# A change to a kernel

A Trainium2 kernel in raw Bass. Each change is traced through the code before it is run; then its result is given, and at the end why.

## The inputs

From the reference program:

~~~python
kernel_name = 'mk_perceiver_d1_seqx_r8_a4fb94'
~~~

The reference program's inputs, by name, type and shape:

~~~text
x: float32 [4, 128, 128]
ctx_1024: float32 [4, 2048, 128]
mask_1x1xSxS2_ff0: float32 [1, 1, 128, 2048]
L0_xattn_Wq: float32 [128, 128]
L0_xattn_bq: float32 [128]
L0_xattn_Wk: float32 [128, 128]
L0_xattn_bk: float32 [128]
L0_xattn_Wv: float32 [128, 128]
L0_xattn_bv: float32 [128]
L0_xattn_Wo: float32 [128, 128]
L0_xattn_bo: float32 [128]
L0_attn_W_in: float32 [128, 128]
L0_attn_W_out: float32 [128, 128]
L0_attn_Wp: float32 [384, 128]
L0_attn_bp: float32 [384]
L0_attn_alpha_log: float32 [128]
L0_attn_delta_bias: float32 [128]
L0_attn_log_gamma: float32 []
L0_ffn_w1: float32 [512, 128]
L0_ffn_b1: float32 [512]
L0_ffn_w2: float32 [128, 512]
L0_ffn_b2: float32 [128]
~~~

## The kernel

This version passes the check below. Parts that the changes do not touch are left out, as marked.

~~~python
import concourse.bass as bass
from concourse import mybir
from contextlib import ExitStack
import math
# ... lines 5 to 10 stand in the diff
P = 128
HEAD_COLS = 9
SQUARINGS = 24
SQ_PERIOD = 4
TINY = 1e-36
LN_EPS = 1e-5
EPS = 1e-12
EPS_A = 1e-4
TWO_ONES = 1.0019378662109375
def perceiver_block(nc, x, ctx_in, mask, Wq, bq, Wk, bk, Wv, bv, Wo, bo, W_in, W_out, Wp, bp,
                    alpha_log, delta_bias, log_gamma, w1, b1, w2, b2, ident_in, gather_in, head_rows_in, out):
    B, T, D = x.shape
    KEYS = ctx_in.shape[1]
    HEADS = 16
    HD = D // HEADS
    PAIRS = HEADS // 2
    CHUNKS = KEYS // 512
    KT = KEYS // P
    HID = w1.shape[0]
    HB = HID // P
# ... lines 31 to 33 left out
    ALL_CHUNKS = B * CHUNKS
    EARLY = CHUNKS
    FIRST = 2 * CHUNKS
    CTX_SLOTS = 6
# ... lines 38 to 47 left out
    HALF_ROWS = 64
    LOADS = 16 * 4
    BK, BQ, BV, ALPHA, DBIAS, BP0, B1_0, VECS = 0, 1, 2, 3, 4, 5, 8, 12
    ctx = ExitStack()
    with ctx:
# ... lines 53 to 58 left out
        ident = sb("ident", [P, P])
# ... lines 60 to 64 left out
        w_nat = sb("w_nat", [P, 6, D])
        w1_nat = sb("w1_nat", [P, HB, D])
        w2_nat = sb("w2_nat", [P, HID])
        kvT = sb("kvT", [P, 3, D])
        wT = sb("wT", [P, 6, D])
        W_IN, W_OUT, W_O, W_P = 0, 1, 2, 3
        w1T = sb("w1T", [P, HB, P])
        w2T = sb("w2T", [P, HB, D])
        vec_nat = sb("vec_nat", [VECS, P])
        vec = sb("vec", [P, VECS])
# ... lines 75 to 89 left out
        ctx_buf = sb("ctx_buf", [P, CTX_SLOTS, 4, D])
        ctxT = sb("ctxT", [P, EARLY, 512])
        k_parts = sb("k_parts", [P, 3, B * KEYS], BF16)
# ... lines 93 to 95 left out
        k_rows = sb("k_rows", [P, 4, KEYS], BF16)
# ... lines 97 to 106 left out
        mask_sb = sb("mask_sb", [P, KEYS])
# ... lines 108 to 111 left out
        power = sb("power", [P, 2, 2, P])
        sq_junk = sb("sq_junk", [P, 2, P])
        fro = sb("fro", [P, 2])
        fro_inv = sb("fro_inv", [P, 2])
        ray = sb("ray", [P, 4])
        norm_inv = sb("norm_inv", [P, 2])
        ray_all = sb("ray_all", [P, 4])
        sv = sb("sv", [P, 12])
# ... lines 120 to 125 stand in the diff
         ) = (gates[:, i, :] for i in range(18))
        STATE = q32[:, :]
        q_dram = nc.dram_tensor("q_rows_dram", (PAIRS, 2, HALF_ROWS, TOK), BF16, kind="Internal").ap()
        k_dram = nc.dram_tensor("k_parts_dram", (B, D, PARTS, KEYS), BF16, kind="Internal").ap()
        ld = {n: sem("ld_" + n) for n in ("ident", "x", "x_rest", "wk", "wq", "wv", "vec_qk", "vec", "ssm", "w", "mlp",
                                          "mask", "rows")}
        ctx_loaded = [sem(f"ctx_loaded{c}") for c in range(CTX_SLOTS)]
        ctx_turned = sem("ctx_turned")
        ctxT_ready = sem("ctxT_ready")
        k_done = sem("k_done")
        v_done = sem("v_done")
# ... lines 137 to 142 left out
        pow_ready = sem("pow_ready")
# ... lines 144 to 159 left out
        v_half_ready = sem("v_half_ready")
# ... lines 161 to 168 left out
        def once(name):
            return sems[name] if name in sems else sem(name)
        def wait(eng, s, value):
            if isinstance(value, int) and value <= 0:
                return
            eng.wait_ge(s, value)
# ... lines 175 to 181 left out
        def cols(h):
            return slice(HALF * h, HALF * h + HALF)
        block = ctx.enter_context(nc.Block())
        def store_k(eng, n):
            b, c = divmod(n, CHUNKS)
            eng.dma_start(k_dram[b, :, :, 512 * c:512 * c + 512], k_parts[:, :, 512 * n:512 * n + 512]
                          ).then_inc(k_stored[b % 2] if b else k_first[c], 16)
        def load_half_pair(eng, i, h, keys, loaded):
            b, p = divmod(i, PAIRS)
            at, first = HALF_ROWS * h, 16 * p + HD * h
            n = keys.stop - keys.start
            triples = k_dram[b, first:first + HD, :, keys].rearrange("r i n -> (r i) n")
            eng.dma_start(k_rows[at:at + 2 * TRIPLE, i % 4, keys],
                          triples.unsqueeze(1).broadcast_to((TRIPLE, 2, n))).then_inc(loaded, 16)
            eng.dma_start(k_rows[at + 2 * TRIPLE:at + ROWS, i % 4, keys], k_dram[b, first:first + HD, 0, keys]
                          ).then_inc(loaded, 16)
        all_keys = slice(0, KEYS)
        first_tokens, rest_tokens = slice(0, T), slice(T, TOK)
# ... lines 200 to 205 left out
            else:
                eng.dma_start(rows[:, 2 * TRIPLE:ROWS, tok], q_parts[:, part, tok]).then_inc(once("q_stored"), 16)
        def load_q(eng, tok, s):
            batches = slice(tok.start // T, tok.stop // T)
            for h in range(2):
                at = HALF_ROWS * h
                eng.dma_start(q_all[at:at + ROWS, :, batches, :].rearrange("r p b t -> r p (b t)"),
                              q_dram[:, h, 0:ROWS, tok].rearrange("p m t -> m p t")).then_inc(s, 16)
# ... lines 214 to 220 stand in the diff
            load_ctx(0)
            sp.dma_start(w_kv[:, 0, :], Wk).then_inc(ld["wk"], 16)
            for n in range(1, EARLY):
                load_ctx(n)
            sp.dma_start(w_kv[:, 1, :], Wv).then_inc(ld["wv"], 16)
            sp.dma_start(mask_sb[:, :], mask.rearrange("a b q k -> (a b q) k")).then_inc(ld["mask"], 16)
            for n in range(EARLY, CTX_SLOTS):
                load_ctx(n)
            def load_pair(i):
# ... lines 230 to 235 stand in the diff
            store_chunk(0)
            for n in range(CTX_SLOTS, FIRST):
                load_ctx(n)
            for n in range(1, EARLY):
                store_chunk(n)
            sp.wait_ge(once("k_ones_ready"), 1)
            for half in range(2):
                for c in range(2 * half, 2 * half + 2):
                    sp.wait_ge(k_first[c], 16)
                load_half_pair(sp, 0, 0, slice(KEYS // 2 * half, KEYS // 2 * half + KEYS // 2), first_heads[half])
            for i in range(1, 4):
                load_half_pair(sp, i, 0, all_keys, k_rows_loaded[i])
            for n in range(FIRST, FIRST + 4):
                load_ctx(n)
            sp.dma_start(w1_nat[:, :, :], w1.rearrange("(a p) d -> p a d", p=P)).then_inc(ld["mlp"], 16)
            sp.dma_start(w2_nat[:, :], w2).then_inc(ld["mlp"], 16)
            sp.dma_start(w_nat[:, W_IN, :], W_in).then_inc(ld["ssm"], 16)
            sp.dma_start(w_nat[:, W_OUT, :], W_out).then_inc(ld["ssm"], 16)
            store_chunk(EARLY)
            for i in range(4, ALL_PAIRS):
                if i % PAIRS == 0:
                    sp.wait_ge(k_stored[i // PAIRS % 2], 16 * CHUNKS * (2 if i // PAIRS == 3 else 1))
                load_pair(i)
                if i == 5:
                    sp.wait_ge(once("q_parts_ready"), 2)
                    for part in range(PARTS):
                        store_q(sp, part, rest_tokens)
                elif i == 6:
                    sp.wait_ge(once("q_stored"), 16 * 6)
                    load_q(sp, rest_tokens, once("q_loaded"))
                if i < PAIRS - 1:
                    store_chunk(i + 1)
                elif i % 2 == 0 and FIRST + (i - PAIRS) // 2 < ALL_CHUNKS:
# ... lines 269 to 274 stand in the diff
                        sp.dma_start(vec_nat[at:at + n, :], v.rearrange("(a p) -> a p", p=P)).then_inc(ld["vec"], 16)
                    sp.dma_start(w_nat[:, W_O, :], Wo).then_inc(ld["w"], 16)
                    sp.dma_start(w_nat[:, W_P:W_P + 3, :], Wp.rearrange("(a p) d -> p a d", p=P)).then_inc(ld["w"], 16)
            for h in range(2):
                sp.wait_ge(once("out_ready"), h + 1)
                sp.dma_start(out[2 * h:2 * h + 2, :, :].rearrange("b t d -> t b d"), xn[:, 2 * h:2 * h + 2, :]
                             ).then_inc(stored, 16)
            sp.wait_ge(stored, 32)
        @block.tensor
        def _(pe):
# ... lines 285 to 289 left out
            pe.wait_ge(ld["ident"], 16)
            def turn(dst, src):
                return pe.transpose(dst, src, ident[:, :])
            def turn_ctx(bank, n):
                pe.wait_ge(ctx_loaded[n % CTX_SLOTS], 16 * (n // CTX_SLOTS) + 16)
                for j in range(4):
                    t = turn(ps[:, bank, P * j:P * j + P], ctx_buf[:, n % CTX_SLOTS, j, :])
                t.then_inc(ctx_turned, 1)
            def project_k(bank, n):
                pe.wait_ge(ctxT_ready, n + 1)
                pe.matmul(ps[:, bank, :], kvT[:, 0, :], ctxT[:, n % EARLY, :], start=True, stop=True
                          ).then_inc(k_done, 1)
            def project_v(bank, n):
                for j in range(4):
                    t = pe.matmul(ps[:, bank, P * j:P * j + P], ctxT[:, n % EARLY, P * j:P * j + P], kvT[:, 1, :],
                                  start=True, stop=True)
                t.then_inc(v_done, 1)
            def turn_xn(bank, first, n):
                for i in range(first, first + n):
                    t = turn(ps[:, bank, P * i:P * i + P], xn[:, i, :])
                t.then_inc(once("xn_turned"), 1)
            turn_ctx(0, 0)
            pe.wait_ge(ld["wk"], 16)
            turn(ps[:, 2, 0:P], w_kv[:, 0, :])
            pe.wait_ge(ld["vec_qk"], 32)
            pe.transpose(ps[:, 2, 3 * P:3 * P + 2], vec_nat[0:2, :], ident[0:2, 0:2]).then_inc(once("kqv_turned"), 1)
            turn_ctx(1, 1)
            pe.wait_ge(once("kT_ready"), 1)
            project_k(4, 0)
            pe.wait_ge(ld["wq"], 16)
            turn(ps[:, 2, P:2 * P], w_kv[:, 2, :]).then_inc(once("kqv_turned"), 1)
            pe.wait_ge(once("xn_ready"), 1)
            turn_xn(3, 0, 1)
            turn_ctx(0, 2)
            project_k(5, 1)
            pe.wait_ge(once("qT_ready"), 2)
            pe.matmul(ps[:, 2, 0:P], kvT[:, 2, :], xnT[:, 0:T], start=True, stop=True).then_inc(once("q_done"), 1)
            turn_ctx(1, 3)
            pe.wait_ge(r1_ready, 1)
            project_k(4, 2)
            pe.wait_ge(ld["wv"], 16)
            turn(ps[:, 3, P:2 * P], w_kv[:, 1, :]).then_inc(once("kqv_turned"), 1)
# ... lines 332 to 337 left out
            turn_ctx(4, 4)
# ... lines 339 to 344 left out
            pe.wait_ge(ctxT_ready, 5)
            turn_ctx(4, 5)
            pe.wait_ge(once("ones_ready"), 2)
            pe.wait_ge(once("mask_abs_ready"), 2)
            for half in range(2):
                t = pe.matmul(ps[0:1, 0, 0:1], mask_abs[:, half:half + 1], ones[:, 0:1], start=half == 0,
                              stop=half == 1)
# ... lines 352 to 357 left out
            def mask_query(bank, c):
                pe.matmul(ps[:, bank, :], ident[:, :], mask_sb[:, 512 * c:512 * c + 512].rearrange(
                    "q (p j) -> q j p", j=4), start=True, stop=False)
            def mask_key(dst, c, j, first):
                keys = mask_sb[:, 512 * c:512 * c + 512].rearrange("q (p j) -> q j p", j=4)
                pe.matmul(dst, keys[:, j, :], ident[:, :], start=first, stop=False, skip_group_check=True)
            def scores_allowed(u):
# ... lines 365 to 377 left out
                wait(pe, pmax_ready, u - 1)
            def half_scores(u, h, masked):
# ... lines 380 to 383 left out
                rows = slice(HALF_ROWS * h, HALF_ROWS * h + ROWS)
# ... lines 385 to 390 left out
            def keyscores(u, h, masked):
# ... lines 392 to 394 left out
                wait(pe, probs_ready, 2 * u - 1 + h)
                rows = slice(HALF_ROWS * h, HALF_ROWS * h + ALL_ROWS)
                for j in range(4):
                    dst = ps[:, 4 + h, P * j:P * j + P]
                    if masked:
                        mask_key(dst, c, j, j == 0)
                    at = 512 * c + P * j
                    t = pe.matmul(dst, k_rows[rows, i % 4, at:at + P], q_max[rows, i % 2, :],
                                  start=not masked, stop=True, skip_group_check=masked)
                t.then_inc(keyscores_ready, 1)
            def pv(u):
                i, c = divmod(u, CHUNKS)
                if c == 0:
                    wait(pe, oT_ready, i)
                    if i == 0:
                        pe.wait_ge(v_ready, FIRST)
                    elif i >= 2 * PAIRS:
                        pe.wait_ge(v_half_ready, 2 * CHUNKS * (i // PAIRS - 1))
                pe.wait_ge(probs_ready, 2 * u + 2)
                first = 2 * HEAD_COLS * (i % PAIRS)
                for j in range(4):
                    for h in range(2):
                        at = 32 * (2 * (j % 2) + h)
                        t = pe.matmul(ps[at:at + HEAD_COLS, 6, 0:P],
                                      v_all[:, KT * (i // PAIRS) + 4 * c + j, first + HEAD_COLS * h:
                                            first + HEAD_COLS * h + HEAD_COLS],
# ... lines 421 to 423 left out
            def turn_out(i):
                pe.wait_ge(oT_ready, i + 1)
                if i == 0:
                    pe.wait_ge(ld["rows"], 16 * 4)
# ... lines 428 to 432 left out
            def side_taken(i):
                wait(pe, o_copied, i)
                wait(pe, q_max_ready, min(i + 2, ALL_PAIRS))
            def side_turns(i):
                if i > 0:
                    t = turn_out(i - 1)
                if i + 1 < ALL_PAIRS:
                    t = turn_max(i + 1)
                t.then_inc(turned, 1)
# ... lines 442 to 457 stand in the diff
                    half = slice(256 * (at - 2), 256 * (at - 2) + 256)
                    pe.matmul(ps[:, 7, half], kvT[:, 0, :], ctxT[:, n % EARLY, half], start=True, stop=True
                              ).then_inc(k_done, 1)
                elif at in (4, 6):
                    if at == 4:
                        pe.wait_ge(k32_ready, FIRST - EARLY + 2 * m + 2)
                    else:
                        side_taken(i)
                    for j in range(at - 4, at - 2):
                        t = pe.matmul(ps[:, 7, P * j:P * j + P], ctxT[:, n % EARLY, P * j:P * j + P], kvT[:, 1, :],
                                      start=True, stop=True)
                    t.then_inc(v_done, 1)
                elif at == 5:
                    pe.wait_ge(v_half_ready, 2 * m + 1)
                    side_turns(i)
                elif n == ALL_CHUNKS - 2:
                    pe.wait_ge(v_half_ready, 2 * m + 2)
                    pe.wait_ge(ld["ssm"], 32)
                    for w in range(2):
                        t = pe.matmul(ps[:, 7, P * w:P * w + P], w_nat[:, w, :], w_nat[:, w, :], start=True, stop=True)
                    t.then_inc(sq_done, 1)
                elif n == ALL_CHUNKS - 1:
                    pe.wait_ge(v_half_ready, 2 * m + 2)
# ... lines 481 to 496 stand in the diff
                pe.matmul(ps[:, 7, 0:2], ones[:, :], fro[:, :], start=True, stop=True).then_inc(fro_summed, 1)
            def square(k):
                pe.wait_ge(pow_ready, k + 1)
                for w in range(2):
                    t = pe.matmul(ps[:, 7, P * w:P * w + P], power[:, k % 2, w, :], power[:, k % 2, w, :],
                                  start=True, stop=True)
                t.then_inc(sq_done, 1)
            def side_squares(g, i):
# ... lines 505 to 509 left out
                elif at == 1:
                    pe.wait_ge(pow_ready, k + 2)
                    side_turns(i)
                elif at == 2:
                    side_taken(i)
                    square(k + 1)
                elif at == 3:
                    square(k + 2)
                elif at == 4:
                    square(k + 3)
# ... lines 520 to 540 stand in the diff
            def side_last(g, i):
                at = g - RAY_UNITS
                if at == 0:
                    side_taken(i - 1)
                    pe.wait_ge(pow_ready, SQUARINGS + 1)
                    for w in range(2):
                        t = pe.matmul(ps[:, 7, P * w:P * w + P], gram[:, w, :], power[:, 0, w, :],
                                      start=True, stop=True)
# ... lines 549 to 560 left out
            def early_turn(n):
                pe.wait_ge(ctxT_ready, n)
                turn_ctx(4, n)
            def early_k(n):
                pe.wait_ge(k32_ready, n - EARLY)
# ... lines 566 to 569 left out
            def attend(masked):
# ... lines 571 to 585 left out
                pe.matmul(ps[:, 6, T:TOK], kvT[:, 2, :], xnT[:, T:TOK], start=True, stop=True
# ... lines 587 to 592 left out
                pe.wait_ge(ctxT_ready, FIRST)
                pe.wait_ge(k32_ready, FIRST - EARLY)
# ... lines 595 to 598 left out
                pe.wait_ge(v_ready, FIRST)
                for g in range(UNITS):
# ... lines 601 to 614 left out
                    if g < SQUARE_UNITS:
                        side_prep(FIRST + g // 8, g % 8, i)
# ... lines 617 to 622 left out
            def turn_half(h, src, s):
                for b in halves[h]:
                    t = turn(bank(h, TURN)[:, P * (b % 2):P * (b % 2) + P], src[:, b, :])
                t.then_inc(s, 1)
            def by_token(h, at, lhsT, rhs, s):
                for b in halves[h]:
                    t = pe.matmul(bank(h, at)[:, P * (b % 2):P * (b % 2) + P], lhsT[:, P * b:P * b + P], rhs,
                                  start=True, stop=True)
                t.then_inc(s, 1)
            def finish():
# ... lines 633 to 638 stand in the diff
                keep_busy(TURN, WARM_LN2)
                for h in range(2):
                    pe.wait_ge(once("ln_ready"), 2 * h + 2)
                    turn_half(h, xn, once("ln_turned"))
                for h in range(2):
                    pe.wait_ge(once("lnT_ready"), h + 1)
                    pe.matmul(bank(h, RAW_DELTA)[:, 0:HALF], wT[:, W_P, :], xnT[:, cols(h)], start=True, stop=True
                              ).then_inc(once("ssm_done"), 1)
                for h in range(2):
                    for i in range(2):
                        t = pe.matmul(bank(h, RAW_BC)[:, HALF * i:HALF * i + HALF], wT[:, W_P + 1 + i, :],
                                      xnT[:, cols(h)], start=True, stop=True)
                    t.then_inc(once("ssm_done"), 1)
                for h in range(2):
                    pe.matmul(bank(h, RAW_U)[:, 0:HALF], wT[:, W_IN, :], xnT[:, cols(h)], start=True, stop=True
# ... lines 654 to 656 left out
                def project_y(h):
                    pe.wait_ge(once("yhat_ready"), h + 1)
                    by_token(h, Y, q_r1, wT[:, W_OUT, :], once("y_done"))
# ... lines 660 to 662 left out
                def hidden(h):
                    pe.wait_ge(once("lnT_ready"), 2 + h + 1)
                    for i in range(HB):
                        t = pe.matmul(bank(h, HIDDEN + i // 2)[:, HALF * (i % 2):HALF * (i % 2) + HALF], w1T[:, i, :],
# ... lines 667 to 669 left out
                def mlp_out(h, blocks):
                    for i in blocks:
                        pe.wait_ge(once("gelu_ready"), HB * h + i + 1)
                        for b in halves[h]:
                            t = pe.matmul(bank(h, OUT)[:, P * (b % 2):P * (b % 2) + P],
                                          probs[:, i, 0, P * b:P * b + P], w2T[:, i, :],
                                          start=(i == 0 and b % 2 == 0), stop=(i == HB - 1), skip_group_check=True)
# ... lines 677 to 684 left out
                mlp_out(0, range(2, HB)).then_inc(once("mlp_done"), 1)
                hidden(1)
                mlp_out(1, range(HB)).then_inc(once("mlp_done"), 1)
# ... lines 688 to 697 left out
        def _(act):
            act.dma_start(ident[:, :], ident_in).then_inc(ld["ident"], 16)
            rows = lambda v: v.rearrange("(a p) -> a p", p=P)
            for v, at in ((bk, BK), (bq, BQ)):
                act.dma_start(vec_nat[at:at + 1, :], rows(v)).then_inc(ld["vec_qk"], 16)
            act.dma_start(x_sb[:, 0, :], x[0]).then_inc(ld["x"], 16)
            act.dma_start(w_kv[:, 2, :], Wq).then_inc(ld["wq"], 16)
            act.dma_start(x_sb[:, 1:B, :], x[1:B].rearrange("b t d -> t b d")).then_inc(ld["x_rest"], 16)
            def copy(dst, src, s, n=1):
                act.activation(dst, src, ACT.Copy).then_inc(s, n)
            def copy_ctx(bank, n):
                act.wait_ge(ctx_turned, n + 1)
                copy(ctxT[:, n % EARLY, :], ps[:, bank, :], ctxT_ready)
            def first_k(n):
                act.wait_ge(k_done, n + 1)
                act.activation(k_parts[:, 0, 512 * n:512 * n + 512], ps[:, 4 + n % 2, :], ACT.Identity,
                               bias=vec[:, BK:BK + 1]).then_inc(k1_ready, 1)
            def whole_k(n):
                act.wait_ge(k_done, n + 1)
                act.activation(k_32[:, n % 4, :], ps[:, 5, :], ACT.Identity, bias=vec[:, BK:BK + 1]
                               ).then_inc(k32_ready, 1)
            def v_heads(tile, n):
                return v_all[:, tile:tile + n, :].rearrange("p t (h m) -> p (t h) m", m=HEAD_COLS)[:, :, 0:HD]
            def take_vall(bank, n):
                act.wait_ge(v_done, n + 1)
# ... lines 723 to 729 stand in the diff
            act.wait_ge(once("kqv_turned"), 2)
            copy(kvT[:, 2, :], ps[:, 2, P:2 * P], once("qT_ready"))
            act.wait_ge(once("xn_turned"), 1)
            copy(xnT[:, 0:T], ps[:, 3, 0:T], once("qT_ready"))
            copy_ctx(0, 2)
            first_k(1)
            copy_ctx(1, 3)
            first_k(2)
            act.wait_ge(once("kqv_turned"), 3)
            copy(kvT[:, 1, :], ps[:, 3, P:2 * P], once("qT_ready"))
# ... lines 740 to 748 left out
            copy_ctx(4, 4)
# ... lines 750 to 754 left out
            for n in range(EARLY, FIRST):
                whole_k(n)
                if n + 1 < FIRST:
                    copy_ctx(4, n + 1)
                take_vall(7, n)
                if n == EARLY + 1:
                    act.wait_ge(once("xn_turned"), 2)
                    copy(xnT[:, T:TOK], ps[:, 6, T:TOK], once("qT_ready"))
            def exp_unit(u):
                wait(act, pv_done, u - 3)
                for h in range(2):
                    act.wait_ge(keyscores_ready, 2 * u + h + 1)
                    act.activation(probs[:, u % CHUNKS, h, :], ps[:, 4 + h, :], ACT.Exp).then_inc(probs_ready, 1)
            def copy_out(i):
                act.wait_ge(pv_done, CHUNKS * i + CHUNKS)
                wait(act, turned, i + 1)
                copy(oT_sb[:, i % 2, :], ps[:, 6, 0:P], oT_ready)
# ... lines 772 to 779 stand in the diff
                    half = slice(256 * (at - 2), 256 * (at - 2) + 256)
                    act.activation(k_32[:, n % 4, half], ps[:, 7, half], ACT.Identity, bias=vec[:, BK:BK + 1]
                                   ).then_inc(k32_ready, 1)
                elif at == 7 and n == ALL_CHUNKS - 2:
                    act.wait_ge(sq_done, 1)
                    for dst, s in ((gram[:, :, :], once("gram_ready")), (power[:, 0, :, :], pow_ready)):
                        copy(dst.rearrange("p w d -> p (w d)"), ps[:, 7, 0:2 * P], s)
                elif at in (4, 6):
                    act.wait_ge(v_done, FIRST + 2 * m + (at - 2) // 2)
                    copy(v_heads(4 * n + at - 4, 2),
                         ps[:, 7, P * (at - 4):P * (at - 2)].rearrange("p (t m) -> p t m", m=HD), v_half_ready)
            def take_square(k):
                act.wait_ge(sq_done, k + 2)
                if k % SQ_PERIOD == 0:
                    act.wait_ge(fro_inv_ready, 2 * (k // SQ_PERIOD) + 2)
                    for w in range(2):
                        t = act.activation(power[:, (k + 1) % 2, w, :], ps[:, 7, P * w:P * w + P], ACT.Identity,
                                           scale=fro_inv[:, w:w + 1])
                        if w == 0:
                            t.then_inc(once("pow_half"), 1)
                    t.then_inc(pow_ready, 1)
                else:
                    copy(power[:, (k + 1) % 2, :, :].rearrange("p w d -> p (w d)"), ps[:, 7, 0:2 * P], pow_ready)
            def side_squares(g):
# ... lines 804 to 822 stand in the diff
                    act.wait_ge(ld["rows"], 16 * 4)
                    act.activation(sv[:, 3:4], log_gain[:, :], ACT.Exp).then_inc(once("alpha_step"), 1)
                if g > 0 and g % CHUNKS == 0:
                    copy_out(g // CHUNKS - 1)
                if 0 < g <= SQUARE_UNITS:
                    side_prep(FIRST + (g - 1) // 8, (g - 1) % 8)
                elif SQUARE_UNITS < g <= RAY_UNITS:
                    side_squares(g - 1)
            copy_out(ALL_PAIRS - 1)
            act.activation(sv[:, 0:1], vec[:, ALPHA:ALPHA + 1], ACT.Abs).then_inc(once("alpha_step"), 1)
            act.wait_ge(once("alpha_step"), 2)
            act.activation(sv[:, 1:2], sv[:, 0:1], ACT.Exp, scale=-1.0).then_inc(once("alpha_step"), 1)
            for h in range(2):
                act.wait_ge(once("oN_turned"), h + 1)
                act.activation(xnT[:, cols(h)], bank(h, TURN)[:, 0:HALF], ACT.Identity, bias=vec[:, BV:BV + 1]
                               ).then_inc(once("oNT_ready"), 1)
            for h in range(2):
                act.wait_ge(once("ln_turned"), h + 1)
                copy(xnT[:, cols(h)], bank(h, TURN)[:, 0:HALF], once("lnT_ready"))
# ... lines 842 to 854 left out
            def gate_tanh(h, i):
                act.wait_ge(once("ssm_done"), 2 + h + 1)
                act.activation((G_B, G_C)[i][:, cols(h)], bank(h, RAW_BC)[:, HALF * i:HALF * i + HALF], ACT.Tanh,
                               bias=vec[:, BP0 + 1 + i:BP0 + 2 + i]).then_inc(once("tanh_ready"), 1)
# ... lines 859 to 884 left out
            for h in range(2):
                act.wait_ge(once("ln_turned"), 2 + h + 1)
                copy(xnT[:, cols(h)], bank(h, TURN)[:, 0:HALF], once("lnT_ready"))
                for i in range(HB):
                    act.wait_ge(once("h_done"), 2 * h + i // 2 + 1)
                    act.activation(probs[:, i, 0, cols(h)], bank(h, HIDDEN + i // 2)[:, HALF * (i % 2):HALF * (i % 2) + HALF],
                                   ACT.Gelu, bias=vec[:, B1_0 + i:B1_0 + i + 1]).then_inc(once("gelu_ready"), 1)
        @block.gpsimd
        def _(gp):
# ... lines 894 to 896 left out
            def root_inv_halves(norm):
                for h in range(2):
                    two = slice(2 * h, 2 * h + 2)
# ... lines 900 to 915 left out
            def third(n):
                keys = slice(512 * n, 512 * n + 512)
                gp.wait_ge(k2_ready, n + 1)
                gp.tensor_tensor(k_parts[:, 2, keys], k_r1[:, n % 2, :], k_parts[:, 1, keys], ALU.subtract
                                 ).then_inc(k3_ready, 1)
            def split_k(n, step):
                m = n - EARLY
                keys = slice(512 * n, 512 * n + 512)
                k_all, r1 = k_32[:, n % 4, :], k_r1[:, n % 2, :]
                if step == 0:
                    gp.wait_ge(k32_ready, m + 1 if n < FIRST else FIRST - EARLY + 2 * (n - FIRST) + 2)
                    gp.tensor_copy(k_parts[:, 0, keys], k_all).then_inc(split_k_step, 1)
                elif step == 1:
                    gp.wait_ge(split_k_step, 4 * m + 1)
                    gp.tensor_tensor(r1, k_all, k_parts[:, 0, keys], ALU.subtract).then_inc(split_k_step, 1)
                elif step == 2:
                    gp.wait_ge(split_k_step, 4 * m + 2)
                    gp.tensor_copy(k_parts[:, 1, keys], r1).then_inc(split_k_step, 1)
                else:
                    gp.wait_ge(split_k_step, 4 * m + 3)
                    gp.tensor_tensor(k_parts[:, 2, keys], r1, k_parts[:, 1, keys], ALU.subtract
                                     ).then_inc(k3_ready, 1)
                    gp.sem_inc(split_k_step, 1)
            w_halves = ((slice(0, HB), w1_nat[:, :, :].rearrange("p a d -> p (a d)")), (slice(HB, 2 * HB), w2_nat[:, :]))
            flat = lambda t, sl: t[:, sl, :].rearrange("p a d -> p (a d)")
            def binarise(c, half):
                sl, nat = w_halves[half]
                step = once("w_bin_step")
                if c == 0:
                    gp.wait_ge(once("w_neg_ready"), 4)
                    gp.tensor_tensor(flat(w_sgn, sl), flat(w_sgn, sl), flat(w_bin, sl), ALU.subtract).then_inc(step, 1)
                elif c == 1:
                    gp.wait_ge(step, half + 1)
                    gp.wait_ge(once("w_abs_ready"), 2)
                    if half == 0:
                        a = w_abs[:, 0:HB].unsqueeze(2).broadcast_to((P, HB, D))
                    else:
                        a = w_abs[:, HB:HB + 1].unsqueeze(2).broadcast_to((P, HB, D))
                    gp.tensor_tensor(w_bin[:, sl, :], w_sgn[:, sl, :], a, ALU.mult).then_inc(step, 1)
                elif c == 2:
                    gp.wait_ge(step, 2 + half + 1)
                    gp.tensor_tensor(flat(w_bin, sl), flat(w_bin, sl), nat, ALU.subtract).then_inc(step, 1)
# ... lines 958 to 963 stand in the diff
            for half in range(2):
                if half == 1:
                    rest_root()
                for c in range(2 * half, 2 * half + 2):
                    gp.wait_ge(k_first[c], 16)
                load_half_pair(gp, 0, 1, slice(KEYS // 2 * half, KEYS // 2 * half + KEYS // 2), second_heads[half])
            for i in range(1, 4):
                load_half_pair(gp, i, 1, all_keys, second_heads[min(i, 2) + 1])
            def split_max(i):
# ... lines 973 to 975 left out
                wait(gp, turned, i - 1)
# ... lines 977 to 984 left out
            for i in range(ALL_PAIRS):
                split_max(i)
                if i == 0:
                    spread = lambda v: v.rearrange("(a n) -> a n", a=1).broadcast_to((P, D))
                    gp.dma_start(bo_rows[:, :], spread(bo)).then_inc(ld["rows"], 16)
                    gp.dma_start(b2_rows[:, :], spread(b2)).then_inc(ld["rows"], 16)
                    gp.dma_start(log_gain[:, :], log_gamma.broadcast_to((P, 1))).then_inc(ld["rows"], 16)
                    gp.dma_start(gather[:, :], gather_in).then_inc(ld["rows"], 16)
                if i < 4:
                    for step in range(4):
                        split_k(EARLY + i, step)
                n = FIRST + (i - 4) // 2
# ... lines 997 to 1002 stand in the diff
                if 24 <= i < 24 + B:
                    if i == 24:
                        gp.wait_ge(ld["rows"], 16 * 4)
                        gp.wait_ge(ld["x"], 16)
                        gp.wait_ge(ld["x_rest"], 16)
                    gp.tensor_tensor(x_bo[:, i - 24, :], x_sb[:, i - 24, :], bo_rows[:, :], ALU.add
                                     ).then_inc(once("x_bo_ready"), 1)
# ... lines 1010 to 1018 left out
        def _(dve):
            def moments(batches):
                s = once("xn_step")
                first, n = batches[0], len(batches)
                done = 2 * first
# ... lines 1024 to 1029 left out
                dve.tensor_scalar(var_eps[:, first:first + n], mv[:, first:first + n, 1], LN_EPS, None, ALU.add
# ... lines 1031 to 1038 left out
            def split_q_first(bank, tok, done):
                dve.wait_ge(once("q_done"), done // 4 + 1)
                at = slice(0, T) if done == 0 else tok
                dve.tensor_scalar(q32[:, tok], ps[:, bank, at], vec[:, BQ:BQ + 1], 1.0 / math.sqrt(HD), ALU.add, ALU.mult
# ... lines 1043 to 1055 left out
            def weight_sums(half):
                if half == 0:
                    dve.wait_ge(ld["mlp"], 32)
                    dve.tensor_reduce(w_abs[:, 0:HB], w1_nat[:, :, :], AX.X, ALU.add, apply_absolute_value=True
                                      ).then_inc(once("w_abs_step"), 1)
                else:
                    dve.tensor_reduce(w_abs[:, HB:HB + 1], w2_nat[:, :], AX.X, ALU.add, apply_absolute_value=True
                                      ).then_inc(once("w_abs_step"), 1)
            def weight_means():
                dve.wait_ge(once("w_abs_step"), 2)
                dve.tensor_scalar(w_abs[:, 0:HB], w_abs[:, 0:HB], 1.0 / D, None, ALU.mult
                                  ).then_inc(once("w_abs_ready"), 1)
                dve.tensor_scalar(w_abs[:, HB:HB + 1], w_abs[:, HB:HB + 1], 1.0 / HID, None, ALU.mult
                                  ).then_inc(once("w_abs_ready"), 1)
            def weight_signs(half, positive):
                nat = w2_nat[:, :] if half else w1_nat[:, :, :].rearrange("p a d -> p (a d)")
                dst = (w_sgn if positive else w_bin)[:, HB * half:HB * half + HB, :].rearrange("p a d -> p (a d)")
                dve.tensor_scalar(dst, nat, 0.0, None, ALU.is_gt if positive else ALU.is_lt
                                  ).then_inc(once("w_neg_ready"), 1)
            def mask_magnitude():
                dve.wait_ge(ld["mask"], 16)
                for half in range(2):
                    dve.tensor_reduce(mask_abs[:, half:half + 1], mask_sb[:, KEYS // 2 * half:KEYS // 2 * (half + 1)],
# ... lines 1079 to 1083 left out
            def rest_k(n):
                keys = slice(512 * n, 512 * n + 512)
                dve.wait_ge(k1_ready, n + 1)
                wait(dve, k3_ready, n - 1)
                dve.scalar_tensor_tensor(k_r1[:, n % 2, :], ps[:, 4 + n % 2, :], vec[:, BK:BK + 1],
                                         k_parts[:, 0, keys], ALU.add, ALU.subtract).then_inc(r1_ready, 1)
                dve.wait_ge(r1_ready, n + 1)
                dve.tensor_copy(k_parts[:, 1, keys], k_r1[:, n % 2, :]).then_inc(k2_ready, 1)
# ... lines 1092 to 1100 left out
            dve.wait_ge(ld["x"], 16)
            moments((0,))
            normalise_x((0,), 0)
            dve.wait_ge(ld["ident"], 16)
            dve.tensor_copy(ident_bf[:, :], ident[:, :]).then_inc(once("ident_bf_ready"), 1)
# ... lines 1106 to 1109 left out
            for n in range(1, EARLY):
# ... lines 1111 to 1113 left out
            dve.wait_ge(ld["x_rest"], 16)
# ... lines 1115 to 1136 left out
            def max_unit(u):
                i, c = divmod(u, CHUNKS)
                dve.wait_ge(scores_ready, u + 1)
                if c == 0:
                    wait(dve, negmax_ready, i - 1)
# ... lines 1142 to 1144 left out
            def neg_max(i):
                dve.wait_ge(pmax_ready, CHUNKS * i + CHUNKS)
                wait(dve, split_step, 4 * (i - 1))
                dve.tensor_reduce(negmax[:, i % 2, :], pmax[:, i % 2, :, :], AX.X, ALU.max, negate=True
                                  ).then_inc(negmax_ready, 1)
            def add_max(i):
                dve.wait_ge(turned, i + 1)
                wait(dve, keyscores_ready, 2 * CHUNKS * (i - 1))
# ... lines 1153 to 1155 left out
            def copy_out(i):
                b, p = divmod(i, PAIRS)
                dve.wait_ge(turned, i + 3)
                if p == 0:
                    wait(dve, o_ready, b)
# ... lines 1161 to 1169 left out
            def side(g):
# ... lines 1171 to 1180 left out
                if g == SQUARE_UNITS - 4:
                    dve.wait_ge(pow_ready, 1)
# ... lines 1183 to 1185 left out
                elif 0 <= at and m < SQUARINGS // SQ_PERIOD - 1:
                    if at % 8 == 5:
                        dve.wait_ge(pow_ready, SQ_PERIOD * (m + 1) + 1)
# ... lines 1189 to 1212 left out
                    dve.wait_ge(once("q_step"), 5)
                    dve.memset(ps[:, 6, 0:P], 0.0).then_inc(once("out_bank_zeroed"), 1)
                    add_max(0)
                if u >= LEAD:
                    side(u - LEAD)
            for g in range(UNITS - LEAD, UNITS):
                side(g)
            copy_out(ALL_PAIRS - 1)
# ... lines 1221 to 1227 stand in the diff
            dve.tensor_tensor(sv[:, 7:8], sv[:, 3:4], norm_inv[:, 0:1], ALU.mult).then_inc(once("gain_ready"), 1)
            def by_half(a, h):
                return a[:, 2 * h:2 * h + 2, :].rearrange("p b d -> p (b d)")
            def add_and_moments(norm, h, add, producer):
                s = once("ln_step")
                done = 8 * norm + 4 * h
                dve.wait_ge(once(producer), h + 1)
                add(h).then_inc(once("ln_in"), 1)
# ... lines 1236 to 1270 left out
            dve.tensor_scalar(sv[:, 6:7], vec[:, ALPHA:ALPHA + 1], 0.0, sv[:, 2:3], ALU.max, ALU.add
# ... lines 1272 to 1316 left out
            def scan(h):
                dve.wait_ge(once("a_scaled"), h + 1)
                dve.wait_ge(once("u_scaled"), h + 1)
                for b in halves[h]:
                    t = slice(T * b, T * b + T)
# ... lines 1322 to 1349 left out
def kernel(**inputs):
# ... lines 1351 to 1359 left out
    consts = {"ident": _np.eye(P, dtype=_np.float32), "gather": gather, "head_rows": head_rows}
# ... lines 1361 to 1373 left out
~~~

## The check

Each version is built for the chip and then run in the instruction-level simulator with its race detector on. The run must end, and the outputs must be finite and agree with the reference within bounds. A version can fail by a data race, a semaphore race, a deadlock, NaN or inf, wrong values, a read of memory that it has not written, or a refusal by the build. The simulator fills memory that was never written with NaN and refuses most reads of bytes that still belong to an earlier tile.

## Change 1, to the kernel above

~~~diff
--- before.py
+++ after.py
@@ -5,6 +5,7 @@
 F32 = mybir.dt.float32
 BF16 = mybir.dt.bfloat16
 I32 = mybir.dt.int32
+U16 = mybir.dt.uint16
 ALU = mybir.AluOpType
 ACT = mybir.ActivationFunctionType
 AX = mybir.AxisListType
@@ -120,6 +121,15 @@
         w_abs = sb("w_abs", [P, HB + 1])
         ps = ctx.enter_context(nc.psum_tensor("ps", [P, 8, 512], F32))
         w_sgn, w_bin = (k_parts[:, a, 0:KEYS].bitcast(F32).rearrange("p (i n) -> p i n", n=P) for a in range(2))
+        TURNED_FIRST = FIRST + 2
+        TURNED_CTX = ALL_CHUNKS - TURNED_FIRST
+        def part_space(a, first, blocks):
+            return k_parts[:, a, first:first + P * blocks].bitcast(U16)
+        def planes(space):
+            return space.rearrange("p (j h n) -> p j h n", h=2, n=P)
+        ctx_planes, ctx_turn = part_space(2, 0, 8), part_space(2, 8 * P, 8)
+        w_planes, w_turn = part_space(2, KEYS, 12), part_space(0, 2 * KEYS, 12)
+        mlp_planes, mlp_turn = part_space(0, KEYS, 16), part_space(1, KEYS, 16)
         gates = k_parts[:, :, :].rearrange("p a n -> p (a n)")[:, 0:18 * 2 * TOK].bitcast(F32).rearrange(
             "p (i n) -> p i n", n=TOK)
         (SP_ABS, SP_EXP, SP_LN, G_B, G_C, G_R, G_CC, G_A0, DELTA, U_S, G_A, G_Q, G_P, G_D, G_CS, G_S, G_L, G_INV
@@ -214,7 +224,10 @@
         @block.sync
         def _(sp):
             def load_ctx(n):
-                wait(sp, ctx_turned, n - CTX_SLOTS + 1)
+                if n - CTX_SLOTS < TURNED_FIRST:
+                    wait(sp, ctx_turned, n - CTX_SLOTS + 1)
+                else:
+                    sp.wait_ge(once("planes_ready"), n - CTX_SLOTS - TURNED_FIRST + 1)
                 b, c = divmod(n, CHUNKS)
                 sp.dma_start(ctx_buf[:, n % CTX_SLOTS, :, :], ctx_in[b, 512 * c:512 * c + 512, :].rearrange(
                     "(p j) d -> p j d", j=4)).then_inc(ctx_loaded[n % CTX_SLOTS], 16)
@@ -230,6 +243,9 @@
                 wait(sp, keyscores_ready, 2 * CHUNKS * (i - 3))
                 for h in range(2):
                     load_half_pair(sp, i, h, all_keys, k_rows_loaded[i % 4])
+            def turn_planes(src, dst):
+                sp.dma_start(dst.rearrange("d (j n) -> d j n", n=P), src, transpose=True
+                             ).then_inc(once("planes_turned"), 16)
             def store_chunk(n):
                 sp.wait_ge(k3_ready, n + 1)
                 store_k(sp, n)
@@ -269,6 +285,16 @@
                     store_chunk(FIRST + (i - PAIRS) // 2)
                 if i < PAIRS:
                     load_ctx(FIRST + i)
+                n = FIRST + (i - 1) // 2
+                if i % 2 == 1 and TURNED_FIRST <= n < ALL_CHUNKS:
+                    sp.wait_ge(once("planes_ready"), n - TURNED_FIRST + 1)
+                    turn_planes(ctx_planes, ctx_turn)
+                if i == 22:
+                    sp.wait_ge(once("planes_ready"), TURNED_CTX + 1)
+                    turn_planes(w_planes, w_turn)
+                elif i == 26:
+                    sp.wait_ge(once("planes_ready"), TURNED_CTX + 3)
+                    turn_planes(mlp_planes, mlp_turn)
                 if i == PAIRS:
                     for v, at in ((bv, BV), (alpha_log, ALPHA), (delta_bias, DBIAS), (bp, BP0), (b1, B1_0)):
                         n = v.shape[0] // P
@@ -442,16 +468,22 @@
             def side_prep(n, at, i):
                 m = n - FIRST
                 if at == 0:
-                    wait(pe, v_half_ready, 2 * m)
-                    if n == ALL_CHUNKS - 1:
-                        pe.wait_ge(pow_ready, 1)
-                        pe.wait_ge(once("gram_ready"), 1)
-                    turn_ctx(7, n)
+                    if n < TURNED_FIRST:
+                        wait(pe, v_half_ready, 2 * m)
+                        turn_ctx(7, n)
                 elif at == 1:
-                    pe.wait_ge(ctxT_ready, n + 1)
+                    if n < TURNED_FIRST:
+                        pe.wait_ge(ctxT_ready, n + 1)
+                    else:
+                        wait(pe, v_half_ready, 2 * m)
+                        if n == ALL_CHUNKS - 1:
+                            pe.wait_ge(pow_ready, 1)
+                            pe.wait_ge(once("gram_ready"), 1)
                     side_turns(i)
                 elif at in (2, 3):
                     if at == 2:
+                        if n >= TURNED_FIRST:
+                            pe.wait_ge(once("late_ctxT_ready"), n - TURNED_FIRST + 1)
                         side_taken(i)
                     else:
                         pe.wait_ge(k32_ready, FIRST - EARLY + 2 * m + 1)
@@ -481,16 +513,8 @@
                     sum_norms(0)
             def turn_vectors():
                 pe.wait_ge(ld["vec"], 16 * 5)
-                pe.transpose(ps[:, 7, 3 * P:3 * P + VECS], vec_nat[:, :], ident[0:VECS, 0:VECS])
-            def turn_weights(first, n):
-                for i in range(n):
-                    t = turn(ps[:, 7, P * i:P * i + P], w_nat[:, first + i, :])
-                t.then_inc(once("w_turned"), 1)
-            def turn_binary(half):
-                pe.wait_ge(once("w_bin_ready"), 2)
-                for i in range(HB):
-                    t = turn(ps[:, 7, P * i:P * i + P], w_bin[:, HB * half + i, :])
-                t.then_inc(once("w_turned"), 1)
+                pe.transpose(ps[:, 7, 3 * P:3 * P + VECS], vec_nat[:, :], ident[0:VECS, 0:VECS]
+                             ).then_inc(once("vec_turned"), 1)
             def sum_norms(norms):
                 pe.wait_ge(once("ones_ready"), 2)
                 pe.wait_ge(fro_ready, 2 * norms + 2)
@@ -520,21 +544,12 @@
                 elif at == 5:
                     pe.wait_ge(pow_ready, k + 5)
                     side_turns(i)
-                elif at == 6 and m in (0, 1, 3, 4):
+                elif at == 6 and m == 1:
                     side_taken(i)
-                    if m == 0:
-                        pe.wait_ge(ld["w"], 32)
-                        turn_weights(0, 4)
-                    elif m == 1:
-                        turn_vectors()
-                        turn_weights(4, 2)
-                    else:
-                        turn_binary(m - 3)
+                    turn_vectors()
                 elif at == 7 and k + SQ_PERIOD < SQUARINGS:
-                    if m < 2:
-                        pe.wait_ge(once("wT_ready"), m + 1)
-                    elif m > 2:
-                        pe.wait_ge(once("wT_ready"), m)
+                    if m == 1:
+                        pe.wait_ge(once("vec_ready"), 1)
                     else:
                         side_taken(i)
                     sum_norms(m + 1)
@@ -633,6 +648,7 @@
                 pe.wait_ge(o_ready, B)
                 for h in range(2):
                     turn_half(h, o_nat, once("oN_turned"))
+                pe.wait_ge(once("wT_ready"), 3)
                 for h in range(2):
                     pe.wait_ge(once("oNT_ready"), h + 1)
                     by_token(h, PROJ, xnT, wT[:, W_O, :], once("attn_done"))
@@ -723,7 +739,7 @@
                 copy(v_heads(4 * n, 4), ps[:, bank, :].rearrange("p (t m) -> p t m", m=HD), v_ready)
             copy_ctx(0, 0)
             act.wait_ge(once("kqv_turned"), 1)
-            copy(kvT[:, 0, :], ps[:, 2, 0:P], once("vec_ready"))
+            act.activation(kvT[:, 0, :], ps[:, 2, 0:P], ACT.Copy)
             copy(vec[:, 0:2], ps[:, 2, 3 * P:3 * P + 2], once("kT_ready"))
             copy_ctx(1, 1)
             first_k(0)
@@ -772,8 +788,9 @@
             def side_prep(n, at):
                 m = n - FIRST
                 if at == 0:
-                    act.wait_ge(v_done, FIRST + 2 * m)
-                    copy_ctx(7, n)
+                    if n < TURNED_FIRST:
+                        act.wait_ge(v_done, FIRST + 2 * m)
+                        copy_ctx(7, n)
                 elif at in (2, 3):
                     act.wait_ge(k_done, FIRST + 2 * m + at - 1)
                     act.wait_ge(split_k_step, 4 * (m + 1))
@@ -804,19 +821,9 @@
                 m, at = divmod(g - SQUARE_UNITS, 8)
                 if at in (0, 2, 3, 4):
                     take_square(SQ_PERIOD * m + (0, 0, 1, 2, 3)[at])
-                elif at == 6 and m == 0:
-                    act.wait_ge(once("w_turned"), 1)
-                    copy(wT[:, 0:4, :].rearrange("p a d -> p (a d)"), ps[:, 7, :], once("wT_ready"))
                 elif at == 6 and m == 1:
-                    act.wait_ge(once("w_turned"), 2)
-                    copy(wT[:, 4:6, :].rearrange("p a d -> p (a d)"), ps[:, 7, 0:2 * P], once("vec_ready"))
-                    copy(vec[:, 2:VECS], ps[:, 7, 3 * P + 2:3 * P + VECS], once("wT_ready"))
-                elif at == 6 and m == 3:
-                    act.wait_ge(once("w_turned"), 3)
-                    copy(w1T[:, :, :].rearrange("p a d -> p (a d)"), ps[:, 7, :], once("wT_ready"))
-                elif at == 6 and m == 4:
-                    act.wait_ge(once("w_turned"), 4)
-                    copy(w2T[:, :, :].rearrange("p a d -> p (a d)"), ps[:, 7, :], once("wT_ready"))
+                    act.wait_ge(once("vec_turned"), 1)
+                    copy(vec[:, 2:VECS], ps[:, 7, 3 * P + 2:3 * P + VECS], once("vec_ready"))
             for g in range(UNITS):
                 exp_unit(g)
                 if g == 8:
@@ -958,6 +965,36 @@
                 else:
                     gp.wait_ge(step, 4 + half + 1)
                     gp.tensor_tensor(flat(w_bin, sl), flat(w_bin, sl), nat, ALU.add).then_inc(once("w_bin_ready"), 1)
+            def to_planes(space, nat, s):
+                gp.tensor_copy(planes(space), nat.bitcast(U16).rearrange("p (j n h) -> p j h n", h=2, n=P)).then_inc(s, 1)
+            def from_planes(dst, space, s):
+                gp.tensor_copy(dst.bitcast(U16).rearrange("p (j n h) -> p j h n", h=2, n=P), planes(space)).then_inc(s, 1)
+            def part_ctx(n):
+                c = n - TURNED_FIRST
+                gp.wait_ge(ctx_loaded[n % CTX_SLOTS], 16 * (n // CTX_SLOTS) + 16)
+                wait(gp, once("planes_turned"), 16 * c)
+                to_planes(ctx_planes, ctx_buf[:, n % CTX_SLOTS, :, :].rearrange("p j d -> p (j d)"),
+                          once("planes_ready"))
+            def join_ctx(n):
+                c, m = n - TURNED_FIRST, n - EARLY - FIRST
+                gp.wait_ge(once("planes_turned"), 16 * c + 16)
+                gp.wait_ge(v_done, FIRST + 2 * m + 2 if m >= 0 else n - EARLY + 1)
+                from_planes(ctxT[:, n % EARLY, :], ctx_turn, once("late_ctxT_ready"))
+            def part_weights():
+                gp.wait_ge(ld["w"], 32)
+                gp.wait_ge(ld["ssm"], 32)
+                to_planes(w_planes, w_nat[:, :, :].rearrange("p a d -> p (a d)"), once("planes_ready"))
+            def join_weights():
+                gp.wait_ge(once("planes_turned"), 16 * TURNED_CTX + 16)
+                from_planes(wT[:, :, :].rearrange("p a d -> p (a d)"), w_turn, once("wT_ready"))
+            def part_mlp(half):
+                gp.wait_ge(once("w_bin_ready"), 2)
+                to_planes(mlp_planes[:, 2 * HID * half:2 * HID * half + 2 * HID],
+                          flat(w_bin, slice(HB * half, HB * half + HB)), once("planes_ready"))
+            def join_mlp(half):
+                gp.wait_ge(once("planes_turned"), 16 * TURNED_CTX + 32)
+                from_planes((w1T, w2T)[half][:, :, :].rearrange("p a d -> p (a d)"),
+                            mlp_turn[:, 2 * HID * half:2 * HID * half + 2 * HID], once("wT_ready"))
             for n in range(EARLY):
                 third(n)
             gp.wait_ge(once("k_ones_ready"), 1)
@@ -997,6 +1034,20 @@
                 if i >= 4 and n < ALL_CHUNKS:
                     for step in range(2 * (i % 2), 2 * (i % 2) + 2):
                         split_k(n, step)
+                n = FIRST + (i + 1) // 2
+                if i % 2 == 1 and TURNED_FIRST <= n < ALL_CHUNKS:
+                    part_ctx(n)
+                n = FIRST + (i - 1) // 2
+                if i % 2 == 1 and TURNED_FIRST <= n < ALL_CHUNKS:
+                    join_ctx(n)
+                if i == 19:
+                    part_weights()
+                elif i == 22:
+                    join_weights()
+                elif i in (24, 25):
+                    part_mlp(i - 24)
+                elif i in (27, 28):
+                    join_mlp(i - 27)
                 if 20 <= i < 24:
                     binarise(i - 20, 0)
                     binarise(i - 20, 1)
@@ -1221,7 +1272,7 @@
             normalise(B - 1)
             dve.memset(q_r1[:, :].rearrange("p (b t) -> p b t", b=B)[:, :, 0:1], 0.0
                        ).then_inc(once("first_step_ready"), 1)
-            dve.wait_ge(once("wT_ready"), 2)
+            dve.wait_ge(once("vec_ready"), 1)
             dve.tensor_tensor(sv[:, 5:6], vec[:, BP0:BP0 + 1], vec[:, DBIAS:DBIAS + 1], ALU.add
                               ).then_inc(once("small_ready"), 1)
             dve.wait_ge(once("norm_ready"), 1)
~~~

### Trace

**Step 1: the hunks, in order.**
- Constants: `U16`. `TURNED_FIRST = FIRST + 2`, `TURNED_CTX`, and six `uint16` views over `k_parts`.
- `load_ctx`: another wait once `n - CTX_SLOTS >= TURNED_FIRST`.
- `turn_planes`: a transposing DMA on the sync queue, +16 on `planes_turned`.
- Sync loop: transposes for late chunks at odd `i`, for weights at 22 and for the MLP at 26, each behind `planes_ready`.
- PE `side_prep`: `turn_ctx(7, n)` only for early chunks. `late_ctxT_ready` is new, and the bank 7 waits move to `at == 1`.
- PE: `turn_weights` and `turn_binary` go, and `vec_turned` is new. `finish` waits for `wT_ready` 3.
- ACT: the `kvT` copy loses its `vec_ready` increment. Late context and weight copies go.
- Pool: `part_*` and `join_*`, with their places in the `i` loop.
- DVE: `wT_ready` 2 becomes `vec_ready` 1.

**Step 2: sizes.** The first-half/second-half loops over `k_first[c]` give CHUNKS = 4, so KEYS = 2048. With B = 4, FIRST = 8, ALL_CHUNKS = 16, TURNED_FIRST = 10, TURNED_CTX = 6, and ALL_PAIRS = 32. One chunk is 512 fp32 = 1024 u16 per partition, which is 8 blocks. Weights are 6·256 = 1536, which is 12 blocks. The MLP is 8·256 = 2048, which is 16 blocks. All widths match the views.

**Step 3: is the layout right?** `planes[n, j, h, d]` is half h of `ctx[n, j, d]`. A transpose of each 128-column block gives `turn[d, j, h, n]`. `from_planes` writes `dst[d, (j n h)]`, so `ctxT[d, 128j + n] = ctx[n, j, d]`, the layout of the removed PE turns. The blockwise reading of the DMA's 3-D destination is not stated by the Trainium skill. Its listed limits hold on the visible lines: 2-byte elements, sync queue, SBUF destination and 128 partitions. Only sync transposes here, so two streams never overlap.

**Step 4: were the borrowed bytes free at first write?** `ctx_planes` is part 2, columns 0 to 1023, first written at Pool `i = 3`. Pool has by then executed `gp.wait_ge(k_first[c], 16)` for all four batch 0 chunks, so their stores have landed. `w_turn` is batch 2's part 0, written at sync `i = 22`, after sync's `k_stored` wait at `i = 16`. The MLP views are batch 1 bytes, stored before sync `i = 8`. The `gates` views overlap the scratch, and their visible gate writes follow `ssm_done`, which follows PE's `wT_ready` 3.

**Step 5: does the plane source survive each transpose?** `part_ctx(n)` does `wait(gp, once("planes_turned"), 16 * c)`. For chunk 11 (c = 1) it needs 16, so transpose 10 has finished reading `ctx_planes`. For chunk 15 (c = 5) it needs 80. The source is guarded.

**Step 6: does the destination `ctx_turn` survive until it is joined?** There is a single `ctx_turn`. Pool by hand:
- `i = 3`: `part_ctx(10)` makes `planes_ready` 1.
- `i = 5`: `part_ctx(8 + 6//2 = 11)` runs first and makes `planes_ready` 2. Then `join_ctx(8 + 4//2 = 10)` reads `ctx_turn`.
- `i = 7`: `part_ctx(12)` makes 3, then `join_ctx(11)`.

Sync by hand:
- `i = 5`: n = 10, waits for `planes_ready` 1 and transposes 10 into `ctx_turn`.
- `i = 7`: n = 11, waits for `planes_ready` 2 and transposes 11 into `ctx_turn`.

The value 2 is reached when `part_ctx(11)` completes, which precedes `join_ctx(10)` on Pool. So the wait does not cover the read by `from_planes(ctxT[...], ctx_turn, ...)`.

**Step 7: does another sync wait close it?** Before the transpose at `i = 7`, sync has `load_pair(7)`: `wait(sp, keyscores_ready, 2 * CHUNKS * (i - 3))` = 32, pairs 0 to 3, units up to 15. PE meets `late_ctxT_ready` 1 only at chunk 10, `at == 2`, g = 18. Unit 15's key scores do not depend on that side step: pair 3 draws on `split_max(3)`, and PE's `side_taken(3)` asks at most `q_max_ready` 5, that is `split_max(4)`. Neither covers the tail of Pool `i = 5`.

`load_ctx(15)` waits for `ctx_turned` 10, chunk 9's PE turn at g = 8. The last `store_chunk` was chunk 7, whose `k3_ready` came at Pool `i = 3`. `late_ctxT_ready` is never waited on by sync. No printed line orders the read ahead of the write.

**Step 8: the steady state.** At sync `i = 9`, transpose 12 needs `planes_ready` 3, from `part_ctx(12)` at Pool `i = 7`, again just before `join_ctx(11)`. `load_pair(9)` needs 48 key scores, units up to 23; PE around there can imply `split_max(6)`, not the join at Pool `i = 7`, which PE needs only at g = 26. The same gap recurs through chunk 15, whose transpose at sync `i = 15` waits for 6, reached before `join_ctx(14)` at Pool `i = 13`. The final `join_ctx(15)` at `i = 15` has no following context transpose.

**Step 9: the waits that might deadlock.** Pool `i = 5` needs `planes_turned` 16 from sync `i = 5`, which needs key scores of pairs 0 and 1 only. `join_ctx(10)` has m = -2 and needs `v_done` 7, from the early phase. Pool `i = 9` needs 48 from sync `i = 9`, gated by key scores up to pair 5, which do not need Pool's work at 9. Chunk 12's PE read is at g = 34, after gp's `i = 9` can run. `load_ctx`'s new branch needs n >= 16 and is never taken. No cycle appears.

**Step 10: removed waits and renamed increments.** `vec_ready` now has one producer, the ACT copy after `vec_turned`, and both PE and DVE wait for 1. The `kvT` copy's increment was not the one PE used; PE waits for `kT_ready`, on the following ACT copy. `wT_ready` comes from three Pool joins in order. The bank 7 waits that left `at == 0` reappear at `at == 1`, ahead of `side_turns`.

**Step 11: weights and MLP.** These use separate destinations, `w_turn` and `mlp_turn`, each transposed once. `join_weights` waits for 112 and `join_mlp` for 128, the totals after 7 and 8 transposes. They close.

**Step 12: weighing.** The build's acceptance of the transposing access pattern is the smaller doubt. The fault expected first is the write of `ctx_turn` by transpose 11 against `join_ctx(10)`'s unordered read. `planes_ready` releases the DMA just as Pool turns to that read, so the two also lie close in time. A race detector should report a data race.

Verdict before the run: it fails with a data race (chance of passing: 9 in 100).

### Result

The version failed with a data race.

~~~text
RaceCondition: Single-core race (core 0)
WRITE(k_parts) without proper synchronization with prior op READ(k_parts) which is Pool instruction #78, but this WRITE is only synchronized with Pool instructions through #77. The current op is SDMA packets on HWDGE queue of SP (qSPDynamicHW) engines 0,1,2,3,4,5,6,7,8,9,10,11,12,13,14,15 (#63 on engine 0).
Prior Instruction I-9907 :  PL TensorCopy wait:S[v_done]>=7 out=[dt.uint16@ctxT_set+2048:[[4096, 128], [256, 4], [1, 2], [2, 128]]] in=[dt.uint16@k_parts_set+17408:[[24576, 128], [1, 1024]]]  update:S[late_ctxT_ready]++1
Current Instruction I-146 :  SP DmaTransposeAnt wait:S[planes_ready]>=2 out=[dt.uint16@k_parts_set+17408:[[24576, 128], [128, 8], [1, 128]]] in=[dt.uint16@k_parts_set+16384:[[24576, 128], [1, 1024]]] tile_src_rows=16 tile_src_cols=128  update:S[planes_turned]+=16
~~~

## Trying a fix

Step 6 found it: the prior read is join_ctx(10), Pool #78 with v_done 7, and the write is transpose 11 behind planes_ready 2, covering Pool only through #77. Sync must wait for the previous join; late_ctxT_ready already counts those reads, so waiting there keeps Pool's order.

~~~diff
--- before.py
+++ after.py
@@ -289,4 +289,5 @@
                 if i % 2 == 1 and TURNED_FIRST <= n < ALL_CHUNKS:
                     sp.wait_ge(once("planes_ready"), n - TURNED_FIRST + 1)
+                    wait(sp, once("late_ctxT_ready"), n - TURNED_FIRST)
                     turn_planes(ctx_planes, ctx_turn)
                 if i == 22:
~~~

Transposes 11 to 15 now wait for 1 to 5 joins, so every read of ctx_turn ends before its next write, and planes_turned has one context transpose outstanding. The first needs no wait. The new risk is a cycle, but join 14 needs only transpose 14 and v_done 14, from chunk 10, all before sync 15. Weights and MLP use separate destinations. A hidden fault in the left-out gate code or the transpose layout remains the larger doubt. Chance of passing: 79 in 100.

The patched version passed the check.

The run reported no race in the simulator; the patched version was not run on a chip. The patch cures the fault at each reuse, and gives up overlap of a transpose with the previous join. Placing `join_ctx` before `part_ctx` on Pool, so that `planes_ready` follows the join, might make the same order; it is untried. "join 14 needs only" omits `part_ctx(15)` ahead of it, with `ctx_loaded` and `planes_turned` 80, both supplied before sync 15. It also omits Pool's earlier work, such as `split_max(13)`, whose lines are partly left out; the passing run shows no cycle there.

## Why change 1 failed

A DMA that overwrites a buffer must be ordered after the buffer's last reader. The message reports a break of that rule; the code shows that the order is missing. Before the change, late chunks were turned by PE into bank 7 and copied out by ACT, with waits at each reuse, so `ctx_turn` did not exist.

On a chip the engines run independently and unsynchronised access is a real hazard, as the Trainium skill's big-picture page says. An early transpose could put chunk 11's data into chunk 10's `ctxT`; not run.

The trace in hindsight. The forecast was right. Steps 6 and 7 decided it, and both hold. Recounted: six late chunks, 32 key scores before pair 7, `v_done` 7, weight and MLP totals 112 and 128; all agree with the code. Step 9's "key scores of pairs 0 and 1 only" is too strong: before its transpose at `i = 5` sync also waits for `q_parts_ready` 2, `k3_ready` 7, `ctx_turned` 8 and `planes_ready` 1.

The passing run settles for the simulator the doubts of steps 3 and 9, the blockwise transposing pattern and a possible cycle, since the patched version keeps both the pattern and the waits. Step 3 rested partly on a guess there; the message shows the destination as 8 blocks of 128. Steps 4 and 7 draw on SP, PE, Pool and DVE code that is partly left out.

To carry over. When a DMA refills a single staging buffer each trip, check that the waits order it after the last reader of its destination as well as after the producer of its source; a source-ready count raised by the same engine just before that read does not cover it.
